# A change to a kernel

A Trainium2 kernel in raw Bass. Each change is traced through the code before it is run; then its result is given, and at the end why.

## The inputs

From the reference program:

~~~python
kernel_name = 'mk_adj_ffn_d1_adj_r2_e3c1ee'
~~~

The reference program's inputs, by name, type and shape:

~~~text
x: float32 [16, 512, 128]
adj: float32 [16, 512, 512]
L0_gnn_W_t: float32 [128, 128]
L0_gnn_b_t: float32 [128]
L0_gnn_W_h: float32 [128, 128]
L0_gnn_theta: float32 [128, 128]
L0_ffn_Wr: float32 [128, 8]
L0_ffn_W1s: float32 [128, 512]
L0_ffn_b1s: float32 [512]
L0_ffn_W2s: float32 [512, 128]
L0_ffn_b2s: float32 [128]
L0_ffn_W1p: float32 [8, 128, 512]
L0_ffn_b1p: float32 [8, 512]
L0_ffn_W2p: float32 [8, 512, 128]
L0_ffn_b2p: float32 [8, 128]
~~~

## The kernel

This version passes the check below. Parts that the changes do not touch are left out, as marked.

~~~python
from contextlib import ExitStack
import concourse.bass as bass
from concourse import mybir
ALU = mybir.AluOpType
ACT = mybir.ActivationFunctionType
AX = mybir.AxisListType
F32 = mybir.dt.float32
F16 = mybir.dt.float16
I32 = mybir.dt.int32
P = 128
WS = 64.0
BLK = 256
GROUP_BATCHES = (10, 6)
GROUPS = len(GROUP_BATCHES)
RING = 11
AHEAD = 6
EARLY = 4
# ... lines 18 to 23 left out
def build(nc, x, adj, W_t, b_t, W_h, theta, Wr, W1s, b1s, W2s, b2s, W1p, b1p, W2p, b2p, out):
    NB, S, D = x.shape
    T = S // P
    F = W1s.shape[1]
    FC = F // P
    E = Wr.shape[1]
    assert D == P and S == 512 and F == 512 and E == 8 and NB == sum(GROUP_BATCHES) and NB % 2 == EARLY % 2 == 0
    FIRST = [sum(GROUP_BATCHES[:g]) for g in range(GROUPS + 1)]
    REG = NB * S + BLK
    NBLKS = [(2 * n * S - E) // BLK + E for n in GROUP_BATCHES]
    NBLKS[-1] += sum(NBLKS) % 2
    BLK0 = [sum(NBLKS[:g]) for g in range(GROUPS + 1)]
    NK, MOST = sum(NBLKS), max(NBLKS)
# ... lines 37 to 42 left out
    with ExitStack() as ctx:
        def sb(name, shape, dt=F32):
            return ctx.enter_context(nc.sbuf_tensor(name, shape, dt))
        def sem(name):
            return ctx.enter_context(nc.semaphore(name))
        def sem2(name):
            return [sem(name + "_even"), sem(name + "_odd")]
        ps = ctx.enter_context(nc.psum_tensor("ps", [P, 8, 512], F32))
        ident = sb("ident", [P, P])
        ident16 = sb("ident16", [P, P], F16)
        before = sb("before", [P, P], F16)
        ones16 = sb("ones16", [P, P], F16)
# ... lines 55 to 61 left out
        reg_base = sb("reg_base", [P, E])
        w_gnn = sb("w_gnn", [P, 3 * D])
        bt_row = sb("bt_row", [1, D])
        bt16 = sb("bt16", [1, 2, D], F16)
        wr_f = sb("wr_f", [P, E])
        wr16 = sb("wr16", [P, 2, E], F16)
# ... lines 68 to 72 left out
        b2 = sb("b2", [P, E, D])
        b2s_bc = sb("b2s_bc", [P, D])
# ... lines 75 to 107 left out
        keep = sb("keep", [P, NB, 80])
        x2_all = sb("x2_all", [P, NB, T * D])
        t_sum = sb("t_sum", [P, GROUPS, E])
        t_own = sb("t_own", [P, GROUPS, E], F16)
        t_cnt = sb("t_cnt", [P, GROUPS, E])
        t_first = sb("t_first", [P, GROUPS + 1, E])
# ... lines 114 to 118 left out
        t_delta = sb("t_delta", [P, GROUPS, E])
# ... lines 120 to 124 left out
        tab_e = sb("tab_e", [P, NK], I32)
        tab_four = sb("tab_four", [P, NK], I32)
        t_ef = sb("t_ef", [P, NK + 4])
        t_pair = sb("t_pair", [P, NK + 2])
        tab_row = sb("tab_row", [P, NK], I32)
# ... lines 130 to 132 left out
        y_idx = sb("y_idx", [P, GROUPS, BG * 2 * T], I32)
# ... lines 134 to 144 left out
        const_in, bias_in, w_in = sem("const_in"), sem("bias_in"), sem2("w_in")
        const_made, w_high, w_low, setup_v = sem("const_made"), sem("w_high"), sem("w_low"), sem("setup_v")
        b1_turned, b1_out, pad_zeroed, empty_zeroed = sem("b1_turned"), sem("b1_out"), sem("pad_zeroed"), sem("empty_zeroed")
        x_in, adj_in, res_in = sem2("x_in"), sem2("adj_in"), sem2("res_in")
        x2_read, bt_cut = sem("x2_read"), sem("bt_cut")
        x2_saved, xc_saved, keep_saved, scattered = sem2("x2_saved"), sem2("xc_saved"), sem2("keep_saved"), sem2("scattered")
# ... lines 151 to 156 left out
            sem("xc_turned"), sem("xc_out"), sem("logits_done"), sem("gap_exp"), sem("rank_done"), sem("route"), sem("rows_go"))
        counted, count_done, pad_rows, tables, indices = sem("counted"), sem("count_done"), sem("pad_rows"), sem("tables"), sem("indices")
        rows_in, y_saved, rows_turned, xb_out = sem2("rows_in"), sem2("y_saved"), sem("rows_turned"), sem("xb_out")
        up_done, h_done, split_hi, split_done, down_done, y_part, y_done = (
            sem("up_done"), sem("h_done"), sem("split_hi"), sem("split_done"), sem("down_done"), sem("y_part"), sem("y_done"))
# ... lines 162 to 167 stand in the diff
            h = half + (par - n - q) // 2
            return 2 * h + q, h, q
        def known(b):
            return isinstance(b, int)
        def parts(b):
            return [not (known(b) and not 0 <= b - n < NB) for n in range(5)]
        def steps(eng, body):
            for half in (0, 1):
                body(half)
            with eng.Fori(2, NB // 2 - 1) as half:
                body(half)
            for half in range(NB // 2 - 1, NB // 2 + 2):
                body(half)
        def add_after(n):
            return (n - 5) // 3 if n >= 5 and (n - 5) % 3 == 0 and (n - 5) // 3 < ADDS_IN_C else None
        def adds(i):
            left, periods = NB - ADDS_IN_C, NB - EARLY
            return [ADDS_IN_C + n for n in range(left) if round(n * (periods - 1) / (left - 1)) == i]
        def final_in(i):
            def whole(i):
                added = [b for n in range(i + 1) for b in adds(n)]
                return 0 if i < 0 else min(EARLY + i + 1, ADDS_IN_C + len(added))
            return range(whole(i - 1), whole(i))
        CUTS = {2: (0, 1), 3: (2, 3), NB - 1: (4,), NB: (5, 6), NB + 1: (7, 8)}
        def cut_in(step):
            return CUTS.get(step, ()) if known(step) else ()
# ... lines 194 to 197 left out
        def _(sp):
            def x_load(b, turn, p):
                if not (known(b) and b < 2):
                    sp.wait_ge(xn_done, b - 1)
                sp.dma_start(xin[:, p], x[bass.ds(b, 1)].rearrange("a (t p) d -> p (a t) d", p=P)).then_inc(x_in[p], 16)
            def adj_load(b, turn, p):
                if not (known(b) and b < 2):
# ... lines 205 to 207 left out
            def residual_load(b, turn, p):
                if not (known(b) and b < 2):
# ... lines 210 to 219 left out
            def keep_save(b, turn, p):
                sp.wait_ge(route, ROUTE * (b + 1))
                sp.dma_start(keep[:, bass.ds(b, 1), :], kp[:, p]).then_inc(keep_saved[p], 16)
            def body(half):
                for par in range(2):
                    b = back(half, par, 0)[0]
                    s0, s1, s2, s3, s4 = parts(b)
                    ahead = parts(back(half, par, -1)[0])[0]
                    if ahead:
                        x_load(*back(half, par, -1))
                    if s1:
                        residual_load(*back(half, par, 1))
                    if s4:
                        keep_save(*back(half, par, 4))
                    if ahead:
                        adj_load(*back(half, par, -1))
                    if s3:
                        xc_save(*back(half, par, 3))
                    if s2:
                        x2_save(*back(half, par, 2))
                    if known(b):
                        for n in cut_in(b + 1):
                            weights_load(n)
                        if b >= NB:
                            xc_in(b - NB)
# ... lines 245 to 258 left out
            for src, dst in ((W_t, w_gnn[:, 0:D]), (W_h, w_gnn[:, D:2 * D]), (theta, w_gnn[:, 2 * D:3 * D]), (Wr, wr_f[:])):
                sp.dma_start(dst, src).then_inc(const_in, 16)
            sp.dma_start(bt_row[:], b_t.rearrange("(a d) -> a d", a=1)).then_inc(const_in, 16)
# ... lines 262 to 266 left out
            sp.wait_ge(tables, TABLES * GROUPS + 2)
            sp.wait_ge(pad_zeroed, 16 * E)
            sp.wait_ge(empty_zeroed, 16)
            for q in range(2):
                sp.wait_ge(scattered[q], 16 * 2 * T * NB // 2)
# ... lines 272 to 305 left out
            sp.wait_ge(out_saved, 16 * NB)
        @block.gpsimd
        def _(pool):
# ... lines 309 to 311 left out
            pool.dma_start(b1_rows[0:E * FC, :], b1p.rearrange("e (c p) -> (e c) p", p=P)).then_inc(bias_in, 16)
            pool.dma_start(b1_rows[E * FC:(E + 1) * FC, :], b1s.rearrange("(c p) -> c p", p=P)).then_inc(bias_in, 16)
            pool.dma_start(b2[:], b2p.rearrange("(a e) d -> a e d", a=1).to_broadcast([P, E, D])).then_inc(bias_in, 16)
            pool.dma_start(b2s_bc[:], b2s.rearrange("(a d) -> a d", a=1).to_broadcast([P, D])).then_inc(bias_in, 16)
# ... lines 316 to 318 left out
            pool.memset(ones16[:], 1.0).then_inc(const_made, 1)
# ... lines 320 to 362 left out
            def body(half):
                for par in range(2):
                    s0, s1, s2, s3, s4 = parts(back(half, par, 0)[0])
                    if s4:
                        scatter(half, par)
                    if s0:
                        rsqrt1(half, par)
                    if s2:
                        rsqrt2(half, par)
# ... lines 372 to 385 left out
        def _(act):
# ... lines 387 to 416 left out
            def degrees(half, par):
# ... lines 418 to 423 left out
                for t in range(T):
                    last = act.activation(deg_junk[:, t], adj_sb[:, p, t], ACT.Copy, accum_out=mvd[:, p, t, 2:3])
# ... lines 426 to 458 left out
            def body(half):
                for par in range(2):
                    b = back(half, par, 0)[0]
                    s0, s1, s2, s3, s4 = parts(b)
                    if s4:
                        gap(half, par)
                    if s0:
                        degrees(half, par)
                    if s3:
                        high(half, par)
                    if s1:
                        adj_to_sbuf(half, par, 0)
                        adj_to_sbuf(half, par, 1)
                        xn_to_sbuf(half, par)
                    if s3:
                        xc_to_sbuf(half, par)
                    if known(b) and b == NB + 2:
                        act.wait_ge(b1_out, 1)
                        act.wait_ge(adj_turned, T * NB)
                        shared_gelu(0, 0, True)
                    if s1:
                        adj_to_sbuf(half, par, 2)
                    if s2:
                        elu_floor(half, par)
                    if s1:
                        adj_to_sbuf(half, par, 3)
                    if s2:
                        elu(half, par)
                    if s1:
                        messages(half, par, (0, 1, 2, 3))
                    for n in cut_in(b):
                        cut_high(n)
                    if known(b) and b == 0:
                        act.wait_ge(b1_turned, 1)
                        act.activation(b1[:], ps[:, 6, 0:(E + 1) * FC], ACT.Copy).then_inc(b1_out, 1)
                    if known(b) and b == NB + 3:
                        shared_gelu(1, 1, True)
# ... lines 496 to 500 left out
            def gelu(k, q, first):
# ... lines 502 to 504 left out
                for c in range(FC):
                    if c % 2 == 0:
                        act.wait_ge(up_done, 2 * k + c // 2 + 1)
                    last = act.activation(h_sb[:, q, c, 0:BLK], ps[:, 2 * q + c // 2, (c % 2) * BLK:(c % 2 + 1) * BLK], ACT.Gelu,
# ... lines 509 to 532 left out
        def _(dve):
            def normalise_tile(half, par, t):
# ... lines 535 to 539 left out
                last = dve.tensor_scalar(xn[:, t], xin[:, p, t], mvd[:, p, t, 0:1], rs1[:, p, t, 0:1], ALU.subtract, ALU.mult)
                if t == T - 1:
                    last.then_inc(xn_done, 1)
            def normalise2_tile(half, par, t):
# ... lines 544 to 548 left out
                last = dve.tensor_scalar(xn2[:, t], x2[:, p, t], mv2[:, p, t, 0:1], rs2[:, p, t:t + 1], ALU.subtract, ALU.mult)
                if t == T - 1:
                    last.then_inc(xn2_done, 1)
            def low(half, par):
                b, turn, p = back(half, par, 3)
                dve.wait_ge(high_done, b + 1)
                dve.tensor_tensor(xr[:, p, :, 1, :], xn2[:], xr[:, p, :, 0, :], ALU.subtract).then_inc(low_done, 1)
            def first_stats(half, par):
                b, turn, p = back(half, par, 0)
                dve.wait_ge(x_in[p], 16 * (turn + 1))
                for t in range(T):
                    last = dve.bn_stats(stats[:, t], xin[:, p, t])
                last.then_inc(stats1, 1)
            def first_stats_ready(half, par):
                b = back(half, par, 0)[0]
                dve.wait_ge(stats1, 2 * b + 1)
                if not (known(b) and b < 2):
                    dve.wait_ge(eps1, b - 1)
            def first_variances(half, par):
                b, turn, p = back(half, par, 0)
                for t in range(T):
                    last = dve.bn_aggr(mvd[:, p, t, 0:2], stats[:, t])
                last.then_inc(stats1, 1)
            def het_tile(half, par, t):
                b, turn, p = back(half, par, 1)
                dve.wait_ge(th_done, T * b + t + 1)
                dve.scalar_tensor_tensor(out=het[:, t], in0=th[:, t], scalar=1.0, in1=ps[:, 3 + t % 2, D:2 * D],
                                         op0=ALU.subtract, op1=ALU.mult).then_inc(het_done, 1)
            def gate_of(half, par):
                dve.tensor_scalar(gate[:], th[:], 0.5, 0.5, ALU.mult, ALU.add).then_inc(het_done, 1)
            def combine(half, par):
                b, turn, p = back(half, par, 2)
                m = MIX * b
                dve.wait_ge(het_done, HET * (b + 1))
                dve.wait_ge(hom_done, b + 1)
                for t in range(T):
                    dve.scalar_tensor_tensor(out=mix_o[:, t], in0=ps[:, 5, t * D:(t + 1) * D], scalar=rs1[:, p, t, 1:2],
                                             in1=gate[:, t], op0=ALU.mult, op1=ALU.mult).then_inc(mix, 1)
                dve.wait_ge(mix, m + MIX_HOM)
                dve.scalar_tensor_tensor(out=mix_o[:], in0=het[:], scalar=-0.5, in1=mix_o[:], op0=ALU.mult, op1=ALU.add).then_inc(mix, 1)
            def elu_max(half, par):
                b = back(half, par, 2)[0]
                dve.wait_ge(elu_exp, b + 1)
                dve.scalar_tensor_tensor(out=mix_o[:], in0=mix_e[:], scalar=-1.0, in1=mix_o[:], op0=ALU.add, op1=ALU.max).then_inc(mix, 1)
            def residual(half, par):
# ... lines 594 to 596 left out
                dve.tensor_tensor(x2[:, p], x2[:, p], mix_o[:], ALU.add).then_inc(mix, 1)
            def second_stats(half, par, tiles):
# ... lines 599 to 601 left out
                for t in tiles:
                    last = dve.bn_stats(stats2[:, t], x2[:, p, t])
                if t == T - 1:
                    last.then_inc(mix, 1)
# ... lines 606 to 610 left out
            def second_variances(half, par):
                b, turn, p = back(half, par, 2)
                for t in range(T):
                    last = dve.bn_aggr(mv2[:, p, t], stats2[:, t])
                last.then_inc(mix, 1)
            def choose(half, par, s1, s2, s3):
# ... lines 617 to 620 left out
                def less(logit, top, n):
                    dve.wait_ge(route, r + n)
                    dve.tensor_tensor(r_ne[:], logit, r_top[:, top].unsqueeze(2).to_broadcast([P, T, E]), ALU.is_lt).then_inc(route, 1)
                def candidates(n):
                    dve.wait_ge(route, r + n)
                    dve.scalar_tensor_tensor(out=r_cand[:], in0=r_ne[:], scalar=64.0, in1=iota_e[:], op0=ALU.mult, op1=ALU.add).then_inc(route, 1)
                def least(n):
                    dve.wait_ge(route, r + n)
                    dve.tensor_reduce(r_idx[:], r_cand[:], AX.X, ALU.min).then_inc(route, 1)
                def one_hot(k, n):
                    dve.wait_ge(route, r + n)
                    dve.tensor_tensor(hot[k], iota_e[:], r_idx[:].unsqueeze(2).to_broadcast([P, T, E]), ALU.is_equal).then_inc(route, 1)
                if s3:
                    dve.wait_ge(logits_done, b + 1)
                    if not (known(b) and b < 2):
                        dve.wait_ge(keep_saved[p], 16 * turn)
                    dve.tensor_reduce(r_top[:, 0], lg, AX.X, ALU.max).then_inc(route, 1)
# ... lines 638 to 645 left out
                if s3:
                    dve.wait_ge(route, r + 5)
                    dve.scalar_tensor_tensor(out=r_l2[:], in0=hot[0], scalar=-BIG, in1=lg, op0=ALU.mult, op1=ALU.add).then_inc(route, 1)
# ... lines 649 to 652 left out
                if s3:
                    dve.wait_ge(route, r + 6)
                    dve.tensor_reduce(r_top[:, 1], r_l2[:], AX.X, ALU.max).then_inc(route, 1)
# ... lines 656 to 667 left out
                if s3:
                    least(9)
                if s2:
                    second_variances(half, par)
                if s3:
                    one_hot(1, 10)
                if s1:
                    het_tile(half, par, 3)
                if s3:
                    dve.wait_ge(route, r + 11)
                    dve.tensor_tensor(r_mask[:, p], hot[0], hot[1], ALU.add).then_inc(route, 1)
                    dve.tensor_tensor(r_gap[:], r_top[:, 1], r_top[:, 0], ALU.subtract).then_inc(route, 1)
                    dve.wait_ge(route, r + 12)
                    dve.tensor_reduce(r_red[:], r_mask[:, p].rearrange("p t e -> p e t"), AX.X, ALU.add).then_inc(route, 1)
                if s1:
                    gate_of(half, par)
                if s3:
                    dve.wait_ge(route, r + 14)
                    dve.tensor_tensor(prefix[:, 1 - p], prefix[:, p], r_red[:], ALU.add).then_inc(route, 1)
            def place(half, par, s1, s3, s4):
                b, turn, p = back(half, par, 4)
                r = ROUTE * b
                hot2 = kp[:, p, 0:2 * T * E].rearrange("p (k j) -> p k j", k=2)
                pos, w = kp[:, p, 64:72], kp[:, p, 72:80]
                if s1:
                    normalise_tile(half, par, 0)
                    normalise_tile(half, par, 1)
                if s4:
                    dve.wait_ge(rank_done, b + 1)
                    dve.tensor_tensor(r_pos[:], ps[:, 7, 64:64 + T * E].rearrange("p (t e) -> p t e", e=E),
                                      reg_base[:].unsqueeze(1).to_broadcast([P, T, E]), ALU.add).then_inc(route, 1)
                if s1:
                    normalise_tile(half, par, 2)
                if s4:
                    dve.wait_ge(route, r + 16)
                    dve.tensor_tensor(r_prod[:].rearrange("p (k t) e -> p k (t e)", k=2), hot2,
                                      r_pos[:].rearrange("p t e -> p (t e)").unsqueeze(1).to_broadcast([P, 2, T * E]), ALU.mult).then_inc(route, 1)
                if s1:
                    normalise_tile(half, par, 3)
                if s4:
                    dve.wait_ge(route, r + 17)
                    dve.tensor_reduce(pos, r_prod[:], AX.X, ALU.add).then_inc(route, 1)
                    if not (known(b) and b < 2):
# ... lines 711 to 716 stand in the diff
                    dve.reciprocal(w[:, 0:T], r_sum[:]).then_inc(route, 1)
                if s3:
                    normalise2_tile(half, par, 0)
                    normalise2_tile(half, par, 1)
                if s4:
                    dve.wait_ge(route, r + 21)
                    dve.tensor_tensor(w[:, T:2 * T], w[:, 0:T], r_exp[:], ALU.mult).then_inc(route, 1)
                if s3:
                    normalise2_tile(half, par, 2)
                    normalise2_tile(half, par, 3)
            def shared_split(b):
                q = b % 2
                dve.wait_ge(sh_h, FC * (b + 1))
                if b >= 2:
                    dve.wait_ge(sh_down, b - 1)
                dve.tensor_tensor(h_lo[:, q], h_sb[:, q], h_hi[:, q], ALU.subtract).then_inc(sh_split, 1)
            def shared_out(b):
                dve.wait_ge(sh_down, b + 1)
                dve.wait_ge(x2_saved[b % 2], 16 * (b // 2 + 1))
                dve.scalar_tensor_tensor(out=x2_all[:, b], in0=ps[:, 4 + b % 2], scalar=1.0 / WS, in1=x2_all[:, b],
                                         op0=ALU.mult, op1=ALU.add).then_inc(sh_comb, 1)
            def cut_low(n):
                e, q = cut_order(n), n % 2
                dve.wait_ge(w_high, n + 1)
                dve.scalar_tensor_tensor(out=w1[:, e, 1, :], in0=w_stage[:, q, 0, :], scalar=WS, in1=w1[:, e, 0, :],
# ... lines 742 to 782 stand in the diff
                t_past, t_eraw, t_used, t_off, t_row, numbers = (t[:, 0:n] for t in (t_past_all, t_eraw_all, t_used_all, t_off_all, t_row_all, blk_iota))
                dve.tensor_tensor(t_cmp[:], cap_iota[:].unsqueeze(1).to_broadcast([P, E, MAXB]),
                                  t_cnt[:, g].unsqueeze(2).to_broadcast([P, E, MAXB]), ALU.is_lt).then_inc(tables, 1)
                dve.wait_ge(tables, m + 1)
                dve.tensor_reduce(t_nblk[:], t_cmp[:], AX.X, ALU.add).then_inc(tables, 1)
                dve.wait_ge(tables, m + 2)
                dve.tensor_tensor(t_low[:], lower[:], t_nblk[:].unsqueeze(1).to_broadcast([P, E, E]), ALU.mult).then_inc(tables, 1)
                dve.wait_ge(tables, m + 3)
                dve.tensor_reduce(t_start[:], t_low[:], AX.X, ALU.add).then_inc(tables, 1)
                dve.wait_ge(tables, m + 4)
                dve.tensor_tensor(t_end[:], t_start[:], t_nblk[:], ALU.add)
                dve.scalar_tensor_tensor(out=t_delta[:, g], in0=t_start[:], scalar=float(BLK), in1=t_first[:, g], op0=ALU.mult, op1=ALU.subtract).then_inc(tables, 1)
                dve.wait_ge(tables, m + 5)
                dve.tensor_tensor(t_past, t_end[:].unsqueeze(1).to_broadcast([P, n, E]),
                                  numbers.unsqueeze(2).to_broadcast([P, n, E]), ALU.is_le).then_inc(tables, 1)
                dve.wait_ge(tables, m + 6)
                dve.tensor_reduce(t_eraw, t_past, AX.X, ALU.add).then_inc(tables, 1)
                dve.wait_ge(tables, m + 7)
                dve.tensor_scalar(t_used, t_eraw, float(E), None, ALU.is_lt)
                dve.tensor_scalar(t_ef[:, own[0]:own[1]], t_eraw, float(E - 1), None, ALU.min)
                dve.tensor_tensor(t_past, t_eraw.unsqueeze(2).to_broadcast([P, n, E]),
                                  iota_e[:, 0, :].unsqueeze(1).to_broadcast([P, n, E]), ALU.is_equal)
                dve.tensor_scalar(t_row, numbers, float(BLK), float(-PADROW), ALU.mult, ALU.add).then_inc(tables, 1)
                dve.wait_ge(tables, m + 8)
                dve.tensor_tensor(t_past, t_past, t_delta[:, g].unsqueeze(1).to_broadcast([P, n, E]), ALU.mult)
                dve.tensor_tensor(t_row, t_row, t_used, ALU.mult).then_inc(tables, 1)
                dve.wait_ge(tables, m + 9)
                dve.tensor_reduce(t_off, t_past, AX.X, ALU.add).then_inc(tables, 1)
# ... lines 811 to 816 stand in the diff
                dve.tensor_tensor(y_prod.rearrange("p (b k) e -> p b k e", b=n),
                                  keep[:, FIRST[g]:FIRST[g + 1], 0:2 * T * E].rearrange("p b (k e) -> p b k e", e=E),
                                  t_delta[:, g].unsqueeze(1).unsqueeze(1).to_broadcast([P, n, 2 * T, E]), ALU.mult).then_inc(indices, 1)
                dve.wait_ge(indices, 3 * g + 1)
                dve.tensor_reduce(y_off, y_prod, AX.X, ALU.add).then_inc(indices, 1)
                dve.wait_ge(indices, 3 * g + 2)
                dve.tensor_tensor(y_idx[:, g, 0:n * 2 * T].rearrange("p (b k) -> p b k", b=n), y_off.rearrange("p (b k) -> p b k", b=n),
                                  keep[:, FIRST[g]:FIRST[g + 1], 64:72], ALU.add).then_inc(indices, 1)
            def add_up(b):
                q, r = b % 2, b % RING
                dve.tensor_copy(wb[:, q], keep[:, b, 72:80]).then_inc(wb_done, 1)
                dve.wait_ge(gathered[r], 16 * 2 * T * (b // RING + 1))
                dve.wait_ge(wb_done, b + 1)
                for k in range(2):
                    if k == 1:
                        dve.wait_ge(sh_add, 2 * T * b + T)
                    for t in range(T):
# ... lines 834 to 859 stand in the diff
            dve.scalar_tensor_tensor(out=tab_four[:], in0=t_pair[:, 2:NK + 2], scalar=float(E * E), in1=t_pair[:, 0:NK],
# ... lines 861 to 867 stand in the diff
            for g in range(GROUPS):
                make_indices(g)
            dve.wait_ge(sh_down, EARLY)
            def split(k, q, first):
                dve.wait_ge(h_done, 2 * (k + 1))
                if not first:
# ... lines 874 to 876 left out
                dve.tensor_tensor(h_lo[:, q, :, 0:BLK], h_sb[:, q, :, 0:BLK], h_hi[:, q, :, 0:BLK], ALU.subtract).then_inc(split_done, 1)
            def y_to_sbuf(k, turn, q, first):
# ... lines 879 to 882 left out
                o = ps[:, 4 + q].rearrange("p (s h d) -> p s h d", s=2, h=2)
                dve.tensor_tensor(y_half[:, q], o[:, :, 1], b2[:, bass.ds(e, 1), :].to_broadcast([P, 2, D]), ALU.add).then_inc(y_part, 1)
                dve.wait_ge(y_part, k + 1)
                dve.tensor_tensor(y_sb[:, q], o[:, :, 0], y_half[:, q], ALU.add).then_inc(y_done, 1)
# ... lines 887 to 898 left out
            for q in range(2):
                dve.wait_ge(x2_saved[q], 16 * NB // 2)
            for k in range(BLK0[-2] // 2 * 2, NK):
# ... lines 902 to 905 left out
            y_to_sbuf(NK - 1, NK // 2 - 1, 1, False)
            dve.wait_ge(down_done, NK)
            shared_split(EARLY)
            for i in range(NB - EARLY):
                b = EARLY + i
# ... lines 911 to 920 left out
        def _(pe):
            def turn_adj(half, par, n, j):
# ... lines 923 to 927 left out
                for t in range(T):
                    last = pe.transpose(ps[:, j % 2, t * P:(t + 1) * P], adj_sb[:, p, t, j * P:(j + 1) * P], ident[:])
                last.then_inc(adj_turned, 1)
            def turn_xn(half, par):
# ... lines 932 to 935 left out
                for t in range(T):
                    last = pe.transpose(ps[:, 2, t * P:(t + 1) * P], xn[:, t], ident[:])
                last.then_inc(xn_turned, 1)
            def turn_xc(half, par):
                b, turn, p = back(half, par, 3)
                pe.wait_ge(low_done, b + 1)
                if known(b) and b == 0:
# ... lines 943 to 945 left out
                for h in range(2):
                    for t in range(T):
                        last = pe.transpose(ps[:, 6].bitcast(F16)[:, h * S + t * P:h * S + (t + 1) * P], xr[:, p, t, h], ident16[:])
                last.then_inc(xc_turned, 1)
            def project(half, par, tiles):
                b, turn, p = back(half, par, 1)
                pe.wait_ge(xn_out, b + 1)
                for t in tiles:
                    if not (known(b) and b == 0 and t < 2):
# ... lines 955 to 957 left out
                    pe.matmul(ps[:, 3 + t % 2, 0:3 * D], lhs, w_gnn[:], start=True, stop=False)
                    pe.matmul(ps[:, 3 + t % 2, 0:D], ones16[0:1, :], bt16[:, 0], start=False, stop=False)
                    pe.matmul(ps[:, 3 + t % 2, 0:D], ones16[0:1, :], bt16[:, 1], start=False, stop=True).then_inc(proj_done, 1)
            def logits(half, par):
                b, turn, p = back(half, par, 3)
                pe.wait_ge(xc_out, b + 1)
                if known(b) and b == 0:
                    pe.wait_ge(setup_v, 3)
                else:
                    pe.wait_ge(route, ROUTE * (b - 1) + R_RANK_READ)
                for t in range(T):
                    o = ps[:, 7, t * E:(t + 1) * E]
                    hi, lo = (xc[:, p, h, t * P:(t + 1) * P] for h in range(2))
                    pe.matmul(o, hi, wr16[:, 0], start=True, stop=False)
                    pe.matmul(o, hi, wr16[:, 1], start=False, stop=False)
                    last = pe.matmul(o, lo, wr16[:, 0], start=False, stop=True)
                last.then_inc(logits_done, 1)
            def homophily(half, par):
                b, turn, p = back(half, par, 2)
                pe.wait_ge(adj_out, T * (b + 1))
                pe.wait_ge(th_done, T * (b + 1))
                if not (known(b) and b == 0):
                    pe.wait_ge(mix, MIX * (b - 1) + MIX_HOM)
                for t in range(T):
                    for j in range(T):
# ... lines 983 to 988 stand in the diff
                def o(t):
                    return ps[:, 7, 64 + t * E:64 + T * E]
                pe.matmul(o(0), before[:], r_mask[:, p].rearrange("p t e -> p (t e)"), start=True, stop=False)
                for t in range(T - 1):
                    for u in range(t + 1, T):
                        pe.matmul(ps[:, 7, 64 + u * E:64 + (u + 1) * E], ones16[:], r_mask[:, p, t], start=False, stop=False)
                for u in range(T):
                    last = pe.matmul(ps[:, 7, 64 + u * E:64 + (u + 1) * E], ones16[:], prefix[:, p], start=False, stop=(u == T - 1))
                last.then_inc(rank_done, 1)
            def body(half):
                for par in range(2):
                    b = back(half, par, 0)[0]
                    s0, s1, s2, s3, s4 = parts(b)
                    if s2:
                        homophily(half, par)
                    if s1:
                        turn_xn(half, par)
                    if s3:
                        turn_xc(half, par)
                    if s1:
                        turn_adj(half, par, 1, 2)
# ... lines 1010 to 1015 stand in the diff
                        turn_adj(half, par, 0, 0)
                    if s1:
                        project(half, par, (2, 3))
                    if s0:
                        turn_adj(half, par, 0, 1)
                    if s3:
                        rank(half, par)
                    if known(b) and b == 0:
                        pe.wait_ge(bias_in, 16 * 4)
                        pe.transpose(ps[:, 6, 0:P], b1_rows[:], ident[:]).then_inc(b1_turned, 1)
                    if known(b) and b == NB + 1:
                        pe.wait_ge(w_low, 1)
                        shared_up(0, 0, 0, True)
                    if known(b) and b == NB + 2:
                        shared_up(1, 1, 0, False)
            def shared_up(b, q, turn, first):
                pe.wait_ge(xcb_in[q], 16 * (turn + 1))
                for c in range(FC):
# ... lines 1034 to 1036 left out
                    pe.matmul(ps[:, c], hi, xcb[:, q, 0], start=True, stop=False)
                    pe.matmul(ps[:, c], hi, xcb[:, q, 1], start=False, stop=False)
                    pe.matmul(ps[:, c], lo, xcb[:, q, 0], start=False, stop=True).then_inc(sh_up, 1)
            def shared_down(b, q, first):
# ... lines 1041 to 1043 left out
                for t in range(T):
                    o = ps[:, 4 + q, t * D:(t + 1) * D]
                    for c in range(FC):
                        hh, hl = h_hi[:, q, c, t * P:(t + 1) * P], h_lo[:, q, c, t * P:(t + 1) * P]
                        pe.matmul(o, hh, w2[:, E, c, 0], start=(c == 0), stop=False)
                        pe.matmul(o, hh, w2[:, E, c, 1], start=False, stop=False)
                        last = pe.matmul(o, hl, w2[:, E, c, 0], start=False, stop=(c == FC - 1))
                last.then_inc(sh_down, 1)
            pe.wait_ge(const_made, 12)
# ... lines 1053 to 1063 stand in the diff
            pe.wait_ge(w_low, E + 1)
            pe.wait_ge(sh_h, FC * EARLY)
            pe.wait_ge(sh_comb, EARLY)
            def expert(k):
                return pe.value_load(tab_e[0:1, bass.ds(k, 1)], min_val=0, max_val=E - 1)
            def turn_rows(k, turn, q, first):
# ... lines 1070 to 1072 left out
                for h in range(2):
                    for t in range(BLK // P):
                        last = pe.transpose(ps[:, 6 + q].bitcast(F16)[:, h * BLK + t * P:h * BLK + (t + 1) * P],
                                            rows_sb[:, q, t, h * D:(h + 1) * D], ident16[:])
                last.then_inc(rows_turned, 1)
            def up(e, k, q, first):
# ... lines 1079 to 1081 left out
                for c in range(FC):
                    o = ps[:, 2 * q + c // 2, (c % 2) * BLK:(c % 2 + 1) * BLK]
# ... lines 1084 to 1086 left out
                    last = pe.matmul(o, lo, xb[:, q, 0], start=False, stop=True)
                    if c % 2:
                        last.then_inc(up_done, 1)
            def down(e, k, q, first):
# ... lines 1091 to 1093 left out
                o = ps[:, 4 + q].rearrange("p (s h d) -> p s h d", s=2, h=2)
                for c in range(FC):
                    w = w2[:, bass.ds(e, 1), c].rearrange("p a h d -> p (a h d)")
                    for s in range(BLK // P):
                        pe.matmul(ps[:, 4 + q, 2 * s * D:2 * (s + 1) * D], h_hi[:, q, c, s * P:(s + 1) * P], w,
                                  start=(c == 0 and s == 0), stop=False)
                    for s in range(BLK // P):
                        last = pe.matmul(o[:, s, 0], h_lo[:, q, c, s * P:(s + 1) * P], w[:, 0:D],
                                         start=False, stop=(c == FC - 1 and s == BLK // P - 1))
                last.then_inc(down_done, 1)
# ... lines 1104 to 1123 left out
            pe.wait_ge(h_done, 2 * NK)
            pe.wait_ge(y_done, NK)
# ... lines 1126 to 1155 left out
~~~

## The check

Each version is built for the chip and then run in the instruction-level simulator with its race detector on. The run must end, and the outputs must be finite and agree with the reference within bounds. A version can fail by a data race, a semaphore race, a deadlock, NaN or inf, wrong values, a read of memory that it has not written, or a refusal by the build. The simulator fills memory that was never written with NaN and refuses most reads of bytes that still belong to an earlier tile.

## Change 1, to the kernel above

~~~diff
--- before.py
+++ after.py
@@ -162,6 +162,7 @@
         xcb_in, out_saved, gathered = sem2("xcb_in"), sem("out_saved"), [sem(f"gathered{r}") for r in range(RING)]
         sh_up, sh_h, sh_split, sh_down, sh_comb, sh_add, wb_done = (
             sem("sh_up"), sem("sh_h"), sem("sh_split"), sem("sh_down"), sem("sh_comb"), sem("sh_add"), sem("wb_done"))
+        COUNTS = 4
         TABLES = 11
         def back(half, par, n):
             q = (par - n) % 2
@@ -711,6 +712,8 @@
                         dve.wait_ge(scattered[p], 16 * 2 * T * turn)
                     dve.wait_ge(route, r + R_IDX - 1)
                     dve.tensor_copy(idx[:, p], pos).then_inc(route, 1)
+                    if known(b) and b == NB - 1:
+                        shared_split(0)
                     dve.wait_ge(gap_exp, b + 1)
                     dve.tensor_scalar(r_sum[:], r_exp[:], 1.0, WS, ALU.add, ALU.mult).then_inc(route, 1)
                     dve.wait_ge(route, r + 20)
@@ -742,41 +745,20 @@
                                          op0=ALU.mult, op1=ALU.subtract)
                 dve.scalar_tensor_tensor(out=w2[:, e, :, 1], in0=w_stage[:, q, 1, :].rearrange("p (c d) -> p c d", c=FC), scalar=WS,
                                          in1=w2[:, e, :, 0], op0=ALU.mult, op1=ALU.subtract).then_inc(w_low, 1)
-            def body(half):
-                for par in range(2):
-                    b = back(half, par, 0)[0]
-                    s0, s1, s2, s3, s4 = parts(b)
-                    place(half, par, s1, s3, s4)
-                    if s0:
-                        first_stats(half, par)
-                        first_stats_ready(half, par)
-                    if s3:
-                        low(half, par)
-                    if s0:
-                        first_variances(half, par)
-                    if s2:
-                        combine(half, par)
-                    choose(half, par, s1, s2, s3)
-                    for n in cut_in(b):
-                        cut_low(n)
-                    if known(b) and b == NB + 3:
-                        shared_split(0)
-                    if known(b) and b == 0:
-                        cut_router_weights()
-            def cut_router_weights():
-                dve.wait_ge(const_in, 16 * 5)
-                dve.wait_ge(bias_in, 16 * 4)
-                dve.tensor_scalar(wr16[:, 0], wr_f[:], WS, None, ALU.mult).then_inc(setup_v, 1)
-                dve.tensor_tensor(b2[:], b2[:], b2s_bc[:].unsqueeze(1).to_broadcast([P, E, D]), ALU.add).then_inc(setup_v, 1)
-                dve.wait_ge(setup_v, 1)
-                dve.scalar_tensor_tensor(out=wr16[:, 1], in0=wr_f[:], scalar=WS, in1=wr16[:, 0], op0=ALU.mult, op1=ALU.subtract).then_inc(setup_v, 1)
-                dve.wait_ge(setup_v, 3)
-                dve.tensor_scalar(b2[:], b2[:], WS, None, ALU.mult).then_inc(setup_v, 1)
-            dve.wait_ge(const_in, 16 * 5)
-            dve.tensor_copy(bt16[:, 0], bt_row[:]).then_inc(bt_cut, 1)
-            dve.wait_ge(bt_cut, 1)
-            dve.tensor_tensor(bt16[:, 1], bt_row[:], bt16[:, 0], ALU.subtract).then_inc(bt_cut, 1)
-            steps(dve, body)
+            def count_own(g):
+                for q in range(2):
+                    dve.wait_ge(keep_saved[q], 16 * ((FIRST[g + 1] + 1 - q) // 2))
+                dve.tensor_reduce(t_sum[:, g], keep[:, FIRST[g]:FIRST[g + 1], 0:2 * T * E].rearrange("p b (k e) -> p e b k", e=E), AX.XY, ALU.add).then_inc(counted, 1)
+                if g == 0:
+                    dve.tensor_copy(t_first[:, 0], reg_base[:])
+                    dve.memset(t_ef[:, NK:NK + 4], 0.0)
+                dve.wait_ge(counted, COUNTS * g + 1)
+                dve.tensor_copy(t_own[:, g], t_sum[:, g]).then_inc(counted, 1)
+            def count_out(g):
+                dve.wait_ge(count_done, g + 1)
+                dve.tensor_copy(t_cnt[:, g], ps[:, 7, 128:128 + E]).then_inc(counted, 1)
+                dve.wait_ge(counted, COUNTS * g + 3)
+                dve.tensor_tensor(t_first[:, g + 1], t_first[:, g], t_cnt[:, g], ALU.add).then_inc(counted, 1)
             def make_tables(g):
                 m = TABLES * g
                 own, n = [BLK0[g], BLK0[g + 1]], NBLKS[g]
@@ -811,6 +793,46 @@
                 dve.wait_ge(tables, m + 10)
                 dve.scalar_tensor_tensor(out=tab_row[:, own[0]:own[1]], in0=t_row, scalar=float(PADROW), in1=t_off,
                                          op0=ALU.add, op1=ALU.subtract).then_inc(tables, 1)
+            def body(half):
+                for par in range(2):
+                    b = back(half, par, 0)[0]
+                    s0, s1, s2, s3, s4 = parts(b)
+                    place(half, par, s1, s3, s4)
+                    if s0:
+                        first_stats(half, par)
+                        first_stats_ready(half, par)
+                    if s3:
+                        low(half, par)
+                    if s0:
+                        first_variances(half, par)
+                    if s2:
+                        combine(half, par)
+                    if known(b) and b == NB + 1:
+                        count_out(0)
+                    choose(half, par, s1, s2, s3)
+                    for n in cut_in(b):
+                        cut_low(n)
+                    if known(b) and b == NB:
+                        count_own(0)
+                    if known(b) and b == NB + 1:
+                        dve.wait_ge(counted, COUNTS)
+                        make_tables(0)
+                    if known(b) and b == 0:
+                        cut_router_weights()
+            def cut_router_weights():
+                dve.wait_ge(const_in, 16 * 5)
+                dve.wait_ge(bias_in, 16 * 4)
+                dve.tensor_scalar(wr16[:, 0], wr_f[:], WS, None, ALU.mult).then_inc(setup_v, 1)
+                dve.tensor_tensor(b2[:], b2[:], b2s_bc[:].unsqueeze(1).to_broadcast([P, E, D]), ALU.add).then_inc(setup_v, 1)
+                dve.wait_ge(setup_v, 1)
+                dve.scalar_tensor_tensor(out=wr16[:, 1], in0=wr_f[:], scalar=WS, in1=wr16[:, 0], op0=ALU.mult, op1=ALU.subtract).then_inc(setup_v, 1)
+                dve.wait_ge(setup_v, 3)
+                dve.tensor_scalar(b2[:], b2[:], WS, None, ALU.mult).then_inc(setup_v, 1)
+            dve.wait_ge(const_in, 16 * 5)
+            dve.tensor_copy(bt16[:, 0], bt_row[:]).then_inc(bt_cut, 1)
+            dve.wait_ge(bt_cut, 1)
+            dve.tensor_tensor(bt16[:, 1], bt_row[:], bt16[:, 0], ALU.subtract).then_inc(bt_cut, 1)
+            steps(dve, body)
             def make_indices(g):
                 n = GROUP_BATCHES[g]
                 y_prod, y_off = y_prod_all[:, 0:n * 2 * T], y_off_all[:, 0:n * 2 * T]
@@ -834,26 +856,13 @@
                         a = x2_all[:, b, t * D:(t + 1) * D]
                         dve.scalar_tensor_tensor(out=a, in0=yg[:, r, k * T + t], scalar=wb[:, q, k * T + t:k * T + t + 1], in1=a,
                                                  op0=ALU.mult, op1=ALU.add).then_inc(sh_add, 1)
-            for q in range(2):
-                dve.wait_ge(keep_saved[q], 16 * NB // 2)
-            for g in range(GROUPS):
-                last = dve.tensor_reduce(t_sum[:, g], keep[:, FIRST[g]:FIRST[g + 1], 0:2 * T * E].rearrange("p b (k e) -> p e b k", e=E), AX.XY, ALU.add)
-            last.then_inc(counted, 1)
-            dve.tensor_copy(t_first[:, 0], reg_base[:]).then_inc(counted, 1)
-            dve.memset(t_ef[:, NK:NK + 4], 0.0)
-            dve.wait_ge(counted, 2)
-            dve.tensor_copy(t_own[:], t_sum[:]).then_inc(counted, 1)
-            dve.wait_ge(count_done, 1)
-            dve.tensor_copy(t_cnt[:].rearrange("p g e -> p (g e)"), ps[:, 7, 128:128 + GROUPS * E]).then_inc(counted, 1)
-            for g in range(GROUPS):
-                dve.wait_ge(counted, 4 + g)
-                dve.tensor_tensor(t_first[:, g + 1], t_first[:, g], t_cnt[:, g], ALU.add).then_inc(counted, 1)
-            dve.wait_ge(counted, 4 + GROUPS)
+            count_own(GROUPS - 1)
+            shared_split(1)
+            count_out(GROUPS - 1)
+            dve.wait_ge(counted, COUNTS * GROUPS)
             dve.tensor_copy(tab_pad[:], t_first[:, GROUPS]).then_inc(pad_rows, 1)
-            for g in range(GROUPS):
-                make_tables(g)
-                shared_split(1 + g)
-                shared_out(g)
+            make_tables(GROUPS - 1)
+            shared_out(0)
             dve.tensor_copy(tab_e[:], t_ef[:, 0:NK])
             dve.scalar_tensor_tensor(out=t_pair[:], in0=t_ef[:, 1:NK + 3], scalar=float(E), in1=t_ef[:, 0:NK + 2], op0=ALU.mult, op1=ALU.add).then_inc(tables, 1)
             dve.wait_ge(tables, TABLES * GROUPS + 1)
@@ -861,7 +870,7 @@
                                      op0=ALU.mult, op1=ALU.add).then_inc(tables, 1)
             for q in range(2):
                 dve.wait_ge(x2_saved[q], 16 * NB // 2)
-            for b in range(1 + GROUPS, EARLY):
+            for b in range(2, EARLY):
                 shared_split(b)
                 shared_out(b - 1)
             shared_out(EARLY - 1)
@@ -983,6 +992,9 @@
                         last = pe.matmul(ps[:, 5, t * D:(t + 1) * D], adj_t[:, j, t * P:(t + 1) * P], f_sb[:, j],
                                          start=(j == 0), stop=(j == T - 1))
                 last.then_inc(hom_done, 1)
+            def count(g):
+                pe.wait_ge(counted, COUNTS * g + 2)
+                pe.matmul(ps[:, 7, 128:128 + E], ones16[:], t_own[:, g], start=True, stop=True).then_inc(count_done, 1)
             def rank(half, par):
                 b, turn, p = back(half, par, 3)
                 pe.wait_ge(route, ROUTE * b + R_MASK)
@@ -1010,6 +1022,8 @@
                         turn_adj(half, par, 1, 3)
                     if s3:
                         logits(half, par)
+                    if known(b) and b == NB + 1:
+                        count(0)
                     if s1:
                         project(half, par, (0, 1))
                     if s0:
@@ -1053,11 +1067,10 @@
             pe.wait_ge(const_in, 16 * 5)
             pe.wait_ge(bt_cut, 2)
             steps(pe, body)
-            pe.wait_ge(counted, 3)
-            last = pe.matmul(ps[:, 7, 128:128 + GROUPS * E], ones16[:], t_own[:].rearrange("p g e -> p (g e)"), start=True, stop=True)
-            last.then_inc(count_done, 1)
             for b in range(EARLY):
                 shared_down(b, b % 2, b < 2)
+                if b == 0:
+                    count(GROUPS - 1)
                 if b + 2 < EARLY:
                     shared_up(b + 2, b % 2, b // 2 + 1, False)
             pe.wait_ge(tables, TABLES * GROUPS + 2)
~~~

### Trace

1. Hunks in order.
- `COUNTS = 4` is added: the number of `counted` increments per group.
- `place`: `shared_split(0)` is inserted after the `idx` copy when b == NB-1 = 15. It touches `h_lo[:, 0]`, `sh_h`, `sh_split`.
- DVE `body` moves below `make_tables`. New `count_own`, `count_out` touch `keep`, `t_sum`, `t_own`, `t_cnt`, `t_first`, `t_ef`, `counted`, `count_done` and bank 7 columns 128:136.
- `body` gains `count_out(0)` before `choose` at step 17, `count_own(0)` at step 16, and `make_tables(0)` at the end of step 17. `shared_split(0)` leaves the end of step 19.
- DVE tail: the joint count becomes `count_own(1)`, `shared_split(1)`, `count_out(1)`, `make_tables(1)`, `shared_out(0)`. The later loop starts at 2.
- PE: `count(g)` is added, called at step 17 between `logits` and `project`, and after `shared_down(0)` in the tail. The old joint matmul goes.

2. Names and known steps. `steps` runs halves 0, 1, then a register loop 2..6, then 7, 8, 9 statically, so b = 14..19 are integers. Steps 16, 17 and 19 are reached as known. In `place` the batch is step minus 4, so batch 15 is step 19, also known. `count_own`, `count_out`, `make_tables` and `shared_split` stand before `steps(dve, body)`. `cut_router_weights` does too. `make_indices` is called only later.

3. Arithmetic of `counted`. Group 0: `t_sum` gives 1, `t_own` 2, `t_cnt` 3, `t_first` 4. Group 1: 5, 6, 7, 8. The waits are 4g+1, 4g+2 (PE), 4g+3 and finally 4 and 8; each matches. Only DVE increments it in the printed lines, and DVE cannot pass 4g+2 before `count_done` reaches g+1, so PE's wait is met by one increment.

4. Does `count_own(0)` read saved rows only? FIRST[1] = 10, so both waits are 16*5 = 80, for batches 0,2,4,6,8 and 1,3,5,7,9. A 16-per-DMA semaphore can reach a count from mixed partial increments, as the Trainium skill warns about two DMAs in flight on one semaphore. Is batch 10 or 12 able to fill in for batch 8? In `choose`, batch 12 (step 15) executed `dve.wait_ge(keep_saved[p], 16 * turn)` with turn 6, which is 96, and batch 13 (step 16, before `count_own(0)`) waited 96 on the odd one. Save 12 needs `route` at 13 batches, set by `place(12)` in step 16, after the wait of 96 on the even one. So at 96 exactly six saves had been issued, all landed. The later wait of 80 adds no knowledge, and save 12 may increment beside it. Can that count as a race? The value already stands at 96 or more on DVE's own order, so no new increment can meet the wait. The same form existed as `wait_ge(x2_saved[b % 2], 16 ...)` for b = 0 in the tail. The rows 12 writes lie outside `keep[:, 0:10]`.

5. Group 1: `(16+1)//2` = 8 and `16//2` = 8, so 128 on each, all saves. No later save exists.

6. Unincremented writes: `t_first[:, 0]` and the `t_ef` memset carry no increment. The `t_own` copy comes after them on strict-FIFO DVE with increment 2. `count_out(0)` waits `counted` 3 before reading `t_first[:, 0]`, and at least one DVE instruction stands between. `t_end` followed by incremented `t_delta` is the same construction. Values: per-partition sums are at most 80 in group 0, exact in fp16.

7. Bank 7 at step 17. PE issues `logits(14)` (columns 0:32), then `count(0)` (128:136), then `rank(14)` (64:96). `counted` is already 2 from step 16, so `count(0)` may run straight after `logits_done`. Would DVE read `lg` in bank 7 at that time? `count_out(0)` stands before `choose(14)` in step 17 and waits `count_done` 1, so the first `lg` read comes after the count matmul. What of `r_pos` for batch 13, read from 64:96 in `place`? `logits(14)` waits `route` at ROUTE*13 + R_RANK_READ, the read mark of batch 13, so that read precedes both matmuls. The reverse: `rank(14)` waits R_MASK of batch 14, which DVE produces after `count_out(0)` has waited `counted` 3. The `t_cnt` read has therefore finished.

8. Accumulate bits. `start=True` in `count` clears the bits over bank 7 on all four quadrants. The `logits(14)` groups are closed, their data stays, and `rank(14)` opens with its own `start=True` over 64:96. No group is open across it.

9. Deadlock at step 17. DVE waits in `count_out(0)`; PE must get through `homophily(15)`, `turn_xc(14)`, `logits(14)`. `homophily` needs `mix` from step 16; `turn_xc` needs `low(14)`, which precedes `count_out(0)`; `logits` needs `xc_out`, from ACT's `xc_to_sbuf(14)`, which stands before `elu_floor(15)`. `combine(15)` also precedes `count_out(0)`. No cycle. `turn_adj` and `project` are off at 17, since s0 and s1 are false.

10. `shared_split(0)` in `place(15)`. It waits `sh_h` 4, from `shared_gelu(0, 0, True)` in ACT step 18, before ACT's step 19 `gap(15)`. That needs `shared_up(0)`, at the end of PE step 17, fed by `w_low` 1 and `xc_in(0)` at SP step 16. PE then needs `rank(14)`, served by `choose(14)`. DVE's next wait, `gap_exp`, depends on ACT after that gelu. The chain ends. Route counts are unchanged because the split increments `sh_split` only.

11. The earlier `sh_split` lets `shared_down(0)` write bank 4 sooner. DVE's last printed bank 4 read is `het_tile` for batch 15 in step 16, and ACT's gelu follows its step 16 work. The first-use waits are in left-out lines; the printed order already places these readers first.

12. PE tail: `shared_down(0)`, `count(1)` waiting 6, `shared_up(2)`, `shared_down(1)`. DVE sets 6 in `count_own(1)`, before `shared_split(1)` and `count_out(1)`. All bank 7 reads by DVE precede increment 6. The split and out order is still split 1, out 0, split 2, out 1, split 3, out 2, out 3, so `sh_down` and `sh_comb` waits see the old order.

13. `make_tables(0)` early. `t_cnt[:, 0]` and `t_first[:, 0]` are ready, with `counted` 4 waited. Its 11 increments match `TABLES`; group 1 starts at 11. The consumers wait `TABLES * GROUPS + 2` = 24, so a partial table is not read. `cap_iota`, `lower`, `blk_iota` and the scratch declarations are in left-out lines; whether scratch overlaps a pipeline buffer cannot be read from the printed code.

14. `tab_pad` waits 8, so `t_first[:, 2]` is final. `t_pair` reads `t_ef` after `make_tables(1)` waited past both writes.

15. No fault was reached. The riskiest new access is the count matmul into bank 7 next to the logits, closed by `count_out(0)` ahead of `choose` and by the `R_RANK_READ` wait. The remaining doubt is in unseen scratch and constants. The forecast is a pass.

Verdict before the run: it passes the check (chance of passing: 83 in 100).

### Result

The version passed the check.

## Why change 1 passed

A near version deadlocked:

~~~text
DeadlockException: Deadlock detected!
simulate(): machine quiescent with 5 timeline(s) still parked — deadlock:
  Core 0: PE waits for DVE, DVE waits for PE.
  The program has branches, so an instruction said to be still to come may never run.
  Core 0: PE is stuck at I-6001 (EventSemaphore, just before kernel.py:1062): sh_split (Sem190) is 3 and must be >= 4. DVE I-4653 (TensorTensor, kernel.py:735) would add 1, but comes 435 instructions after I-3608, where DVE is stuck; 11 more instructions would add to it.
[cut]
~~~

From that version to this one:

~~~diff
--- before.py
+++ after.py
@@ -871,5 +871,5 @@
             for q in range(2):
                 dve.wait_ge(x2_saved[q], 16 * NB // 2)
-            for b in range(1 + GROUPS, EARLY):
+            for b in range(2, EARLY):
                 shared_split(b)
                 shared_out(b - 1)
~~~

The change could most easily have broken the number of `shared_split` calls, since it moves them within the pipeline and within the tail. PE runs `shared_down` for b = 0..3, and the message shows a wait for `sh_split` 4, likely the one in `shared_down(3)`, whose wait lines are left out.

This version supplies exactly four increments ahead of `shared_out(EARLY - 1)`: `shared_split(0)` in `place`, `shared_split(1)` after `count_own(GROUPS - 1)`, then b = 2 and 3 from `for b in range(2, EARLY)`. Each `shared_out(b - 1)` follows its `shared_split(b)`, as before.

With GROUPS = 2, the near version's `range(1 + GROUPS, EARLY)` starts at 3. That start was right while the removed `for g in range(GROUPS)` loop ran `shared_split(1 + g)` for 1 and 2. With that loop gone, `shared_split(2)` and `shared_out(1)` vanish. Only splits 0, 1 and 3 run, so `sh_split` stops at 3 as printed. DVE is likely parked in `shared_out(EARLY - 1)` on `sh_down` 4, which PE cannot reach. The named I-4653 is likely `shared_split(EARLY)`, far behind; the 11 further instructions fit b = 5..15.

The rule comes from code and message: where the producer's wait can be met only by what the consumer does after its own wait, the producer increments before it must reach the consumer's count.

Group 0's count matmul in bank 7 is ordered by `R_RANK_READ` and by `count_out(0)` before `choose`.

On a chip. No chip run of this version is shown, and a pass in the simulator leaves that open.

The trace in hindsight. Step 12 decided it: it lists splits 1, 2 and 3 in the old order with their outs, which with step 10's split 0 makes four. It did not single out the new loop start as the risk.

Step 12 is false in "All bank 7 reads by DVE precede increment 6": `count_out(1)` reads `ps[:, 7, 128:128 + E]` after it, ordered by `dve.wait_ge(count_done, g + 1)` at 2.

Steps 11 and 13 rested partly on left-out lines, the first-use waits and the scratch declarations. The pass settles both for the simulator only.

To carry over. When calls are moved out of a loop whose range another loop's start was derived from, list the indices every remaining call covers and compare the total with the consumer's semaphore count.
